# A change to a kernel

A Trainium2 kernel in raw Bass. Each change is traced through the code before it is run; then its result is given, and at the end why.

## The inputs

From the reference program:

~~~python
kernel_name = 'mk_decoder_postln_d1_seqx_r2_3d63c7'
~~~

The reference program's inputs, by name, type and shape:

~~~text
x: float32 [8, 512, 512]
ctx_1024: float32 [8, 512, 512]
itok_Sx12_0_8189: int32 [512, 12]
mask_Sx12_bk0: bool [512, 12]
L0_attn_W_qkv: float32 [1536, 512]
L0_attn_b_qkv: float32 [1536]
L0_xattn_Wq: float32 [512, 512]
L0_xattn_Wk: float32 [512, 512]
L0_xattn_Wv: float32 [512, 512]
L0_xattn_Wo: float32 [512, 512]
L0_xattn_bo: float32 [512]
L0_ffn_w1: float32 [512, 2048]
L0_ffn_b1: float32 [2048]
L0_ffn_w2: float32 [2048, 512]
L0_ffn_b2: float32 [512]
~~~

## The kernel

This version passes the check below. Parts that the changes do not touch are left out, as marked.

~~~python
from contextlib import ExitStack
import numpy as np
import concourse.bass as bass
from concourse import mybir
F32 = mybir.dt.float32
F16 = mybir.dt.float16
I32 = mybir.dt.int32
U8 = mybir.dt.uint8
ALU = mybir.AluOpType
ACT = mybir.ActivationFunctionType
AX = mybir.AxisListType
P = 128
B = 8
T = 512
D = 512
H = 16
DH = D // H
TT = T // P
# ... lines 19 to 23 left out
NN = 12
GN = 2
NG = NN // GN
SLOTS = 8
# ... lines 28 to 30 left out
SCALE = float(DH) ** -0.5
START = 1
HIDE = -1e30
Q_UP, K_UP = 64.0, 16.0
W_UP = 64.0
ROW_SCALE = 4096.0
ONES = DH
VW = DH + 1
SIDE = 64
M_ROW = 3 * DH
KS = M_ROW + 2
GROUP = 16
PAIRS = H // 2
STEPS = TT * H // 2
PER_CHUNK = STEPS // KC
E_LAG = 12
V_LAG = E_LAG + 2
# ... lines 48 to 67 left out
V_FIRST = {0: 0, 1: 1, 2: 2, 3: 3}
def aux_items(d, first, last):
    own = (("v0", V_FIRST[d]),) if first and d in V_FIRST else ()
    return own + tuple(item for item in AUX_AT.get(d, ()) if not (last and item[0] in ("qk", "v")))
# ... lines 72 to 76 left out
    before = 2 * KC if first else len(aux_order(True, False)) + 2 * KC - len(aux_order(False, False))
# ... lines 78 to 86 left out
def out_turn(d, first, tail):
    return d % TT == V_LAG % TT and not (first and d < V_LAG + TT) and not (tail and d > V_LAG)
def misc_order(first, tail):
    return [(kind, d) for d in range(TAIL if tail else STEPS) for kind, turn in (("max", max_turn), ("out", out_turn))
            if turn(d, first, tail)]
def misc_number(b, kind, d, first, tail):
    before = 0 if first else len(misc_order(True, False)) + (b - 1) * len(misc_order(False, False))
    return before + misc_order(first, tail).index((kind, d))
RT = TT // 2
RW = RT * P
TURNS = 6
# ... lines 98 to 104 stand in the diff
POOL_V_GROUPS = (3, 4, 5)
DVE_V_GROUPS = tuple(g for g in range(NG) if g not in POOL_V_GROUPS)
def decoder_layer(nc, x, xT, ctxT, idx, mask, wqkvT, bqk, bv, wkT, wvT, wqT, woT, bo, w1, b1, w2, b2,
                  rope, node_scale, ident_in, out):
    outer = ExitStack()
    with outer:
        def alloc(stack):
            sems = []
            def sb(name, shape, dt=F32):
                return stack.enter_context(nc.sbuf_tensor(name, shape, dt))
            def sem(name):
                sems.append(stack.enter_context(nc.semaphore(name)))
                return sems[-1]
            return sb, sem, sems
        sb, sem, _ = alloc(outer)
# ... lines 120 to 130 left out
        def row(v):
            return v.rearrange("(a n) -> a n", a=1).to_broadcast((P, v.shape[0]))
        with ExitStack() as stack:
            sb, sem, sems = alloc(stack)
            rows_ps = stack.enter_context(nc.psum_tensor("rows_ps", [P, 2, T], F32))
            e_ps = stack.enter_context(nc.psum_tensor("e_ps", [P, 2, T], F32))
            AUX = [stack.enter_context(nc.psum_tensor(f"aux{i}", [P, T], F32)) for i in range(2)]
            O = stack.enter_context(nc.psum_tensor("o_ps", [P, T], F32))
            MB = stack.enter_context(nc.psum_tensor("misc_ps", [P, T], F32))
# ... lines 140 to 156 left out
            q_stack = sb("q_stack", [KS, H, T], F16)
            k_stack = sb("k_stack", [KS, H, T], F16)
            v_sb = sb("v_sb", [P, 2, TT, H, VW])
# ... lines 160 to 204 left out
            def _(sp):
# ... lines 206 to 238 left out
                def stack_heads(b, c):
                    sp.wait_ge(bounced[c % 2], START + 32 * (2 * b + c // 2 + 1))
                    stand_alone(sp)
                    if not (isinstance(b, int) and b == 0):
                        sp.wait_ge(e_ready, START + (b - 1) * STEPS + PER_CHUNK * (c + 1))
                        stand_alone(sp)
                    for dst, qk, parts in ((q_stack, 0, (0, 0, 1)), (k_stack, 1, (0, 1, 0))):
                        for i, part in enumerate(parts):
                            sp.dma_start(dst[i * DH:(i + 1) * DH, KC * c:KC * c + KC, :],
                                         qk_dram[c, part, qk].rearrange("(j p) t -> p j t", p=DH))\
# ... lines 249 to 269 left out
                def iteration(b, first=False, last=False, tail=False):
                    for d in range(TAIL if tail else STEPS):
# ... lines 272 to 302 left out
                        if d == X_LOAD and not last and not (isinstance(b, int) and b == B - 2):
# ... lines 304 to 328 left out
            def _(pe):
                def take(number):
                    if not (isinstance(number, int) and number < 2):
# ... lines 332 to 334 left out
                def project(o, which, w, i):
                    f = slice(i * P, (i + 1) * P)
                    for c in range(KC):
                        for k, (x_part, w_part) in enumerate(((in_hi, w_hi), (in_lo, w_hi), (in_hi, w_lo))):
                            mm = pe.matmul(o[:], w_part[:, w, c, f], x_part[:, which, c, :],
                                           start=c + k == 0, stop=c == KC - 1 and k == 2)
                    mm.then_inc(aux_ready, 1)
                def project_v(o, t):
                    for c in range(KC):
                        for k, (x_part, w_part) in enumerate(((in_hi, w_hi), (in_hi, w_lo), (in_lo, w_hi))):
                            mm = pe.matmul(o[:], x_part[:, 0, c, t * P:(t + 1) * P], w_part[:, 2, c, :],
                                           start=c + k == 0, stop=c == KC - 1 and k == 2)
                    mm.then_inc(aux_ready, 1)
                def turn_tree(o, b, t):
# ... lines 349 to 351 left out
                    for f in range(KC):
                        mm = pe.transpose(o[:, f * P:(f + 1) * P], kvT[:, f, n * P:(n + 1) * P], ident[:])
                    mm.then_inc(aux_ready, 1)
# ... lines 355 to 374 left out
                def iteration(b, par, first=False, last=False, tail=False):
                    for d in range(TAIL if tail else STEPS):
                        if not tail:
# ... lines 378 to 381 left out
                            for i in range(2):
                                qt = 2 * (d % 2) + i
                                mm = pe.matmul(rows_ps[:, i, :], q_stack[0:M_ROW, h, qt * P:(qt + 1) * P],
                                               k_stack[0:M_ROW, h, :], start=True, stop=True)
                            mm.then_inc(rows_scored, 1)
# ... lines 387 to 394 left out
                        if v_step(d, first, tail):
                            pair, kt = divmod((d - V_LAG) % STEPS, TT)
                            slot = par if d >= V_LAG else 1 - par
# ... lines 398 to 400 left out
                            for side in range(2):
                                mm = pe.matmul(O[side * SIDE:side * SIDE + VW, :],
                                               v_sb[:, slot, kt, 2 * pair + side, :],
                                               probsT[:, (d - V_LAG) % TT, side, :], start=kt == 0, stop=kt == TT - 1)
                            mm.then_inc(pair_done if kt == TT - 1 else probs_used, 1)
                        if e_step(d, first, tail):
                            pair, kt = divmod((d - E_LAG) % STEPS, TT)
# ... lines 408 to 410 left out
                            for side in range(2):
                                mm = pe.matmul(e_ps[:, side, :], k_stack[:, 2 * pair + side, kt * P:(kt + 1) * P],
                                               q_stack[:, 2 * pair + side, :], start=True, stop=True)
                            mm.then_inc(e_ready, 1)
                        if out_turn(d, first, tail):
                            pe.wait_ge(misc_free, START + misc_number(b, "out", d, first, tail))
                            pe.wait_ge(pair_copied, START + b * PAIRS + (d - V_LAG - TT) // TT + 1)
                            for t in range(TT):
                                mm = pe.transpose(MB[:, t * P:(t + 1) * P], oT[:, t * P:(t + 1) * P], ident[:])
                            mm.then_inc(misc_ready, 1)
# ... lines 421 to 439 left out
            def _(act):
                def split(which, number):
                    act.wait_ge(in_loaded, START + number * 16 + 16)
                    act.activation(in_hi[:, which], in_sb[:], ACT.Copy).then_inc(in_hi_done, 1)
                def split_w(j):
                    act.wait_ge(w_loaded[j], START + 16)
                    act.activation(w_hi[:, j], W_STAGE[j], ACT.Copy, scale=W_UP).then_inc(w_hi_done, 1)
# ... lines 447 to 449 left out
                def raw_of(src, i, turned):
                    act.wait_ge(rot_done, START + turned - 1)
                    c = (i % 2) * KC + i // 2
                    act.activation(raw[:, i % 2, :], src, ACT.Identity, scale=1.0 / W_UP, bias=bqk_sb[:, c:c + 1])\
# ... lines 454 to 467 left out
                def copy_aux(b, par, kind, i, first, last):
# ... lines 469 to 471 left out
                    elif kind == "kv":
                        act.activation(kvT[:, i % KC, 0:T], src, ACT.Copy, scale=1.0 / W_UP).then_inc(aux_free, 1)
                    elif kind == "tree":
                        act.wait_ge(kv_stored[i % NAT], START + b * (16 * 2 * NT // NAT) + 16 * (i // NAT))
                        if i < NT:
                            act.activation(kv_nat[:, i % NAT, :], src, ACT.Copy, scale=scale_sb[:, i:i + 1])\
                                .then_inc(aux_free, 1)
                        else:
                            act.activation(kv_nat[:, i % NAT, :], src, ACT.Copy).then_inc(aux_free, 1)
                    else:
                        slot = par if kind == "v0" else 1 - par
                        act.activation(v_sb[:, slot, i, :, 0:DH], src.rearrange("p (h d) -> p h d", h=H),
                                       ACT.Copy, scale=1.0 / W_UP).then_inc(aux_free, 1)
                def iteration(b, par, first=False, last=False, tail=False):
                    for d in range(TAIL if tail else STEPS):
# ... lines 487 to 489 left out
                        if v_step(d, first, tail) and (d - V_LAG) % TT == TT - 1:
                            pair = (d - V_LAG) // TT
                            act.wait_ge(pair_done, START + b * PAIRS + pair + 1)
# ... lines 493 to 496 left out
                            act.activation(oT[:], O[:], ACT.Copy).then_inc(pair_copied, 1)
                        if e_step(d, first, tail):
                            act.wait_ge(e_ready, START + b * STEPS + d - E_LAG + 1)
                            act.activation(probsT[:, (d - E_LAG) % TT, :, :], e_ps[:], ACT.Exp, scale=1.0 / (Q_UP * K_UP))\
# ... lines 501 to 509 left out
                        if d in W1_SPLIT:
# ... lines 511 to 513 left out
                            act.activation(w1_in[:], w1_in[:], ACT.Copy, scale=W_UP).then_inc(w1_hi_done, 1)
                            act.wait_ge(w1_hi_done, START + 2 * n + 1)
                            act.activation(w1_hi[:], w1_in[:], ACT.Copy).then_inc(w1_hi_done, 1)
# ... lines 517 to 525 left out
            def _(dve):
                dve.memset(O[:], 0.0).then_inc(filled, 1)
# ... lines 528 to 530 left out
                def split_w(j):
                    dve.wait_ge(w_hi_done, START + j + 1)
                    dve.scalar_tensor_tensor(out=w_lo[:, j], in0=W_STAGE[j], scalar=W_UP, in1=w_hi[:, j],
                                             op0=ALU.mult, op1=ALU.subtract).then_inc(w_split, 1)
                swap = [i ^ 1 for i in range(32)]
                def rotate(b, i, number):
# ... lines 537 to 541 left out
                    if not (isinstance(n, int) and n == 0):
# ... lines 543 to 545 left out
                    dve.tensor_tensor(ro, r, cos, ALU.mult).then_inc(rope_step, 1)
                    dve.wait_ge(rope_step, START + 3 * n + 1)
                    dve.tensor_tensor(sh, sh, sin, ALU.mult).then_inc(rope_step, 1)
                    dve.wait_ge(rope_step, START + 3 * n + 3)
                    dve.tensor_tensor(ro, ro, sh, ALU.add).then_inc(rot_done, 1)
# ... lines 551 to 561 left out
                def norm_apply(b, t):
                    dve.wait_ge(rstd_ready, START + b * TT + t + 1)
                    dve.tensor_scalar(xb[:, t, :], xb[:, t, :], mean_var[:, t % 2, 0:1],
                                      rstd[:, t % 2:t % 2 + 1], ALU.subtract, ALU.mult).then_inc(x1_ready, 1)
                def iteration(b, first=False, last=False, tail=False):
                    for d in range(TAIL if tail else STEPS):
# ... lines 568 to 572 left out
                        if max_turn(d, first, tail):
# ... lines 574 to 576 left out
                            dve.tensor_scalar(max_hi[:], MB[0:GROUP, 0:P], 1.0 / ROW_SCALE, None, ALU.mult)\
                                .then_inc(max_hi_done, 1)
                            dve.wait_ge(max_hi_done, START + n + 1)
                            dve.scalar_tensor_tensor(out=max_lo[:], in0=MB[0:GROUP, 0:P], scalar=1.0 / ROW_SCALE,
                                                     in1=max_hi[:], op0=ALU.mult, op1=ALU.subtract)\
# ... lines 582 to 588 left out
                        if out_turn(d, first, tail):
# ... lines 590 to 592 left out
                            pair = MB[:].rearrange("p (t s w) -> p t s w", t=TT, s=2)
                            dve.wait_ge(misc_free, START + misc_number(b, "out", d, first, tail))
                            dve.reciprocal(inv_sum[:].unsqueeze(3), pair[:, :, :, ONES:ONES + 1])\
# ... lines 596 to 600 left out
                            cols = attn[:].rearrange("p t (h d) -> p t h d", h=H)[:, :, h:h + 2, :]
                            dve.tensor_tensor(cols, pair[:, :, :, 0:DH],
                                              inv_sum[:].unsqueeze(3).to_broadcast([P, TT, 2, DH]),
                                              ALU.mult).then_inc(misc_free, 1)
# ... lines 605 to 625 left out
            def _(pool):
# ... lines 627 to 635 left out
                def tree(b, kv, number):
                    pool.wait_ge(aux_free, START + number + 1)
                    src, n = 0, T
                    for level in range(LEVELS):
                        if level:
                            pool.wait_ge(tree_level, START + (b * 2 + kv) * LEVELS + level)
                        pool.tensor_tensor(kvT[:, :, src + n:src + n + n // 2], kvT[:, :, src:src + n:2],
                                           kvT[:, :, src + 1:src + n:2], ALU.add).then_inc(tree_level, 1)
                        src, n = src + n, n // 2
                def add_residual(b, t):
                    pool.wait_ge(xb_ready, START + b * TT + TT)
                    pool.tensor_tensor(xb[:, t, :], attn[:, t, :], xb[:, t, :], ALU.add).then_inc(res_ready, 1)
                def rstd_of(b, t):
# ... lines 649 to 652 left out
                    pool.tensor_scalar(var_eps[:], mean_var[:, t % 2, 1:2], EPS, None, ALU.add)\
# ... lines 654 to 657 left out
                def iteration(b, first=False, last=False, tail=False):
                    for d in range(TAIL if tail else STEPS):
# ... lines 660 to 682 left out
                        if d == X_ROWS_BIAS:
                            pool.wait_ge(x_loaded, START + b * 16 + 16)
                            for t in range(TT):
                                pool.tensor_tensor(xb[:, t, :], xb[:, t, :], bv_sb[:], ALU.add).then_inc(xb_ready, 1)
# ... lines 687 to 693 left out
                pool.wait_ge(late_loaded, START + LATE)
                pool.wait_ge(pad_filled, START + 1)
                pool.wait_ge(rstd_part, START + 1)
                iteration(0, first=True)
                with pool.Fori(0, (B - 4) // 2) as i:
                    iteration(2 * i + 1)
                    iteration(2 * i + 2)
                iteration(B - 3)
                iteration(B - 2)
                iteration(B - 1, last=True)
                iteration(B, tail=True)
# ... lines 705 to 711 stand in the diff
            wo_sb = sb("wo_sb", [P, KC, D])
            b1_sb = sb("b1_sb", [P, WC])
            bias_in = sb("bias_in", [2, 2, D])
            bias_hi = sb("bias_hi", [2, 2, D], F16)
            bias_lo = sb("bias_lo", [2, 2, D], F16)
            bias_rows = sb("bias_rows", [2, 2, D], F16)
            ones_rows = sb("ones_rows", [2, P], F16)
            idx_in = sb("idx_in", [P, TT, NN], I32)
            idx_f = sb("idx_f", [P, TT, NN])
            idx_t = sb("idx_t", [P, TT, NN])
            idx_rows = sb("idx_rows", [P, TT, NN], I32)
            mask_in = sb("mask_in", [P, TT, NN // 4], I32)
            hide = sb("hide", [P, TT, NN])
            nb = sb("nb", [P, SLOTS, GN, 2 * D])
            own = sb("own", [P, 2 * D])
            logits = sb("logits", [P, 2, NN + 1, H])
            top = sb("top", [P, H])
            weights = sb("weights", [P, NN + 1, H])
            total = sb("total", [P, H])
            o_sb = sb("o_sb", [P, 2, D])
# ... lines 732 to 738 left out
            hid = sb("hid", [P, 2, RW])
# ... lines 740 to 742 left out
            rstd = sb("rstd2", [P, 4])
            shift_by = sb("shift_by", [P, 4])
            half = sb("half2", [P, 1])
            consts2, idx_loaded, w_loaded = sem("consts2"), sem("idx_loaded"), sem("w_loaded")
            CONSTS2 = 16 * 4
            WEIGHTS = 16 * 3
            idx_step, idx_ready, hide_ready = sem("idx_step"), sem("idx_ready"), sem("hide_ready")
            bias_step, wo_loaded = sem("bias_step"), sem("wo_loaded")
            gathered = [sem(f"gathered{i}") for i in range(SLOTS)]
            own_loaded, res_loaded = sem("own_loaded"), sem("res_loaded")
# ... lines 753 to 759 stand in the diff
            x2_part, x2_stats, x2_rstd, x2_ready = sem("x2_part"), sem("x2_stats"), sem("x2_rstd"), sem("x2_ready")
            y_part, y_stats, y_rstd, y_ready = sem("y_part"), sem("y_stats"), sem("y_rstd"), sem("y_ready")
            x2_step, y_step = sem("x2_step"), sem("y_step")
            h_psum, h_ready = sem("h_psum"), sem("h_ready")
            mlp_ready, acc_copied, y_added = sem("mlp_ready"), sem("acc_copied"), sem("y_added")
            x2_split = sem("x2_split")
            out_stored = [sem("out_stored0"), sem("out_stored1")]
            def round_of(b, lt):
                return b * 2 + lt // RT
            def is_first(b, lt):
                return isinstance(b, int) and b == 0 and lt < RT
            def is_last(b, lt):
                return isinstance(b, int) and b == B - 1 and lt >= RT
# ... lines 773 to 787 left out
            def slot(lt, g):
                return (lt * NG + g) % SLOTS
            def fills(b, lt, g):
                return b * (TT * NG // SLOTS) + (lt * NG + g) // SLOTS + 1
            def weights_ps(lt):
                return Q[lt % RT][:, 0:(NN + 1) * H].rearrange("p (n h) -> p n h", h=H)
            block = stack.enter_context(nc.Block())
            @block.sync
            def _(sp):
                for s in sems:
                    if s not in gathered:
                        sp.sem_inc(s, START)
                def load_x1(b, lt):
                    if not is_first(b, lt):
                        before = (b, lt - RT) if lt >= RT else (b - 1, lt + RT)
                        sp.wait_ge(turn_ready, START + turn_of(*before, "q") + 1)
                        stand_alone(sp)
                    sp.dma_start(x1_in[:, lt % 2, :],
                                 x1_dram[bass.ds(b, 1), lt * P:(lt + 1) * P, :].rearrange("a p d -> p (a d)"))\
# ... lines 807 to 813 stand in the diff
                    sp.wait_ge(out_added, START + b * TT + lt)
                    stand_alone(sp)
                    sp.dma_start(x1_res[:],
                                 x1_dram[bass.ds(b, 1), lt * P:(lt + 1) * P, :].rearrange("a p d -> p (a d)"))\
                        .then_inc(res_loaded, 16)
                def store(b, half):
                    for lt in tiles(half):
                        sp.wait_ge(y_ready, START + b * TT + lt + 1)
                        stand_alone(sp)
                        sp.dma_start(out[bass.ds(b, 1), lt * P:(lt + 1) * P, :].rearrange("a p d -> p (a d)"),
                                     y_sb[:, lt, :]).then_inc(out_stored[half], 16)
                def round_moves(b, half, ahead):
# ... lines 826 to 838 left out
                    if not (isinstance(b, int) and b * 2 + half < 2):
# ... lines 840 to 845 left out
                for i, v in enumerate((bo, b2)):
                    sp.dma_start(bias_in[:, i, :], v.rearrange("(a n) -> a n", a=1).to_broadcast((2, D)))\
# ... lines 848 to 854 left out
                sp.wait_ge(k_sum, START + NG + 1)
# ... lines 856 to 869 left out
                store(B - 1, 0)
                store(B - 1, 1)
                for s in out_stored:
                    sp.wait_ge(s, START + 16 * B * RT)
            @block.tensor
            def _(pe):
                def turn(number, tile):
                    pe.wait_ge(turn_copied, START + number)
                    for f in range(KC):
                        mm = pe.transpose(TURN[:, f * P:(f + 1) * P], tile[:, f * P:(f + 1) * P], ident[:])
                    mm.then_inc(turn_ready, 1)
# ... lines 881 to 887 stand in the diff
                        pb, pl = last_tile(*last_tile(b, lt - 1))
                        pe.wait_ge(x2_split, START + pb * TT + pl + 1)
                    pe.wait_ge(x1_loaded[lt % 2], START + b * (16 * TT // 2) + 16 * (lt // 2 + 1))
                    turn(turn_of(b, lt, "q"), x1_in[:, lt % 2, :])
                def turn_x2(b, lt):
                    pe.wait_ge(x2_ready, START + b * TT + lt + 1)
                    turn(turn_of(b, lt, "x"), x2[:, lt, :])
                def project_out(b, lt):
                    pe.wait_ge(turn_copied, START + turn_of(b, lt, "o") + 1)
                    pe.wait_ge(out_added, START + b * TT + lt)
                    pe.matmul(PROJ[:], ones_rows[:], bias_rows[:, 0, :], start=True, stop=False)
                    for c in range(KC):
                        mm = pe.matmul(PROJ[:], actT[:, ACT_SLOT["o", lt % RT], c, :], wo_sb[:, c, :],
                                       start=False, stop=c == KC - 1)
                    mm.then_inc(proj_ready, 1)
                def project_query(b, lt):
                    pe.wait_ge(turn_copied, START + turn_of(b, lt, "q") + 1)
                    if not is_first(b, lt):
                        pe.wait_ge(v_mul_dve, START + (b * TT + lt - 1) * len(DVE_V_GROUPS))
                    for c in range(KC):
                        mm = pe.matmul(Q[lt % RT][:], actT[:, ACT_SLOT["q", lt % RT], c, :], wq_sb[:, c, :],
                                       start=c == 0, stop=c == KC - 1)
                    mm.then_inc(q_ready, 1)
                def hidden(b, half, c):
# ... lines 912 to 918 stand in the diff
                def mlp_out(b, half, c):
                    pe.wait_ge(h_ready, START + (b * 2 + half) * WC + c + 1)
                    if c == 0:
                        pe.wait_ge(acc_copied, START + (b * 2 + half) * RT)
                    for i in range(RT):
                        if c == 0:
                            pe.matmul(ACC[i][:], ones_rows[:], bias_rows[:, 1, :], start=True, stop=False)
                        mm = pe.matmul(ACC[i][:], hid[:, c % 2, i * P:(i + 1) * P], w2_sb[:, c, :],
                                       start=False, stop=c == WC - 1)
                    if c == WC - 1:
                        mm.then_inc(mlp_ready, 1)
                def mlp(b, half, attend, more):
                    ab, ah = next_round(b, half)
                    qb, qh = next_round(ab, ah)
                    first, second = ah * RT, ah * RT + 1
                    pe.wait_ge(x2_split, START + b * TT + half * RT + RT)
                    hidden(b, half, 0)
                    for c in range(1, WC):
                        hidden(b, half, c)
                        if attend and c == OUT_AT[0]:
                            turn_out(ab, first)
                        if more and c == QUERY_AT[0]:
                            turn_query(qb, qh * RT)
                        if attend and c == X2_AT[0]:
                            turn_x2(ab, first)
                        if more and c == QUERY_AT[1]:
                            turn_query(qb, qh * RT + 1)
                        if attend and c == OUT_AT[1]:
                            turn_out(ab, second)
                        if attend and c == X2_AT[1]:
                            turn_x2(ab, second)
                        mlp_out(b, half, c - 1)
                        if attend and c == OUT_AT[0]:
                            project_out(ab, first)
                        if more and c == QUERY_AT[0]:
                            project_query(qb, qh * RT)
                        if more and c == QUERY_AT[1]:
                            project_query(qb, qh * RT + 1)
                        if attend and c == OUT_AT[1]:
                            project_out(ab, second)
# ... lines 959 to 980 left out
                mlp(B - 1, 1, False, False)
            @block.scalar
            def _(act):
                act.wait_ge(consts2, START + CONSTS2)
                act.activation(bias_hi[:], bias_in[:], ACT.Copy).then_inc(bias_step, 1)
                def turned(b, lt, kind):
                    act.wait_ge(turn_ready, START + turn_of(b, lt, kind) + 1)
                    act.activation(actT[:, ACT_SLOT[kind, lt % RT]].rearrange("p c t -> p (c t)"), TURN[:], ACT.Copy)\
                        .then_inc(turn_copied, 1)
                def turned_x2(b, lt):
                    act.wait_ge(turn_ready, START + turn_of(b, lt, "x") + 1)
# ... lines 992 to 997 stand in the diff
                                   logits[:, lt % 2].rearrange("p n h -> p (n h)"), ACT.Exp, scale=SCALE)\
                        .then_inc(exp_done, 1)
                def x2_apply(b, lt):
                    s = lt % 2
                    act.wait_ge(x2_rstd, START + b * TT + lt + 1)
                    act.activation(x2[:, lt, :], x2[:, lt, :], ACT.Identity, scale=rstd[:, s:s + 1],
                                   bias=shift_by[:, s:s + 1]).then_inc(x2_ready, 1)
                def y_apply(b, half):
                    for lt in tiles(half):
                        s = 2 + lt % 2
                        act.wait_ge(y_rstd, START + b * TT + lt + 1)
                        act.activation(y_sb[:, lt, :], y_sb[:, lt, :], ACT.Identity, scale=rstd[:, s:s + 1],
                                       bias=shift_by[:, s:s + 1]).then_inc(y_ready, 1)
                def copy_acc(b, half):
                    act.wait_ge(mlp_ready, START + b * 2 + half + 1)
                    act.wait_ge(out_stored[half], START + b * (16 * RT))
                    for lt in tiles(half):
                        act.activation(y_sb[:, lt, :], ACC[lt % RT][:], ACT.Copy).then_inc(acc_copied, 1)
                def mlp(b, half, attend, more):
                    ab, ah = next_round(b, half)
                    qb, qh = next_round(ab, ah)
                    first, second = ah * RT, ah * RT + 1
                    after_first = not (isinstance(b, int) and b * 2 + half == 0)
                    if after_first:
# ... lines 1022 to 1028 stand in the diff
                            turned(ab, first, "o")
                        if more and c == QUERY_AT[0]:
                            turned(qb, qh * RT, "q")
                        if attend and c == EXP_AT[0]:
                            exponentials(ab, second)
                        if attend and c == APPLY_AT[0]:
                            x2_apply(ab, first)
                        if attend and c == X2_AT[0]:
                            turned_x2(ab, first)
                        if more and c == QUERY_AT[1]:
                            turned(qb, qh * RT + 1, "q")
                        if attend and c == OUT_AT[1]:
                            turned(ab, second, "o")
                        if more and c == EXP_AT[1]:
                            exponentials(qb, qh * RT)
                        if attend and c == APPLY_AT[1]:
# ... lines 1045 to 1061 stand in the diff
                turned_x2(0, 1)
                mlp(0, 0, True, True)
                with act.Fori(0, B - 2) as b:
                    mlp(b, 1, True, True)
                    mlp(b + 1, 0, True, True)
                mlp(B - 2, 1, True, True)
                mlp(B - 1, 0, True, False)
                mlp(B - 1, 1, False, False)
                y_apply(B - 1, 0)
                copy_acc(B - 1, 1)
                y_apply(B - 1, 1)
            @block.vector
            def _(dve):
                def key_sums(b, lt, groups):
                    n = b * TT + lt
                    q = Q[lt % RT][:]
                    dve.wait_ge(q_ready, START + n + 1)
                    def multiply(g):
                        if g < NG:
                            dve.wait_ge(gathered[slot(lt, g)], (16 * GN) * fills(b, lt, g))
                            kk = nb[:, slot(lt, g), :, 0:D]
                            dve.tensor_tensor(kk, kk, q.unsqueeze(1).to_broadcast([P, GN, D]), ALU.mult)\
                                .then_inc(k_mul, 1)
                        else:
                            dve.wait_ge(own_loaded, START + n * 16 + 16)
                            dve.tensor_tensor(own[:, 0:D], own[:, 0:D], q, ALU.mult).then_inc(k_mul, 1)
                    def reduce(g):
                        dve.wait_ge(k_mul, START + n * (NG + 1) + g + 1)
                        if g < NG:
                            dve.tensor_reduce(logits[:, lt % 2, g * GN:(g + 1) * GN, :],
                                              nb[:, slot(lt, g), :, 0:D].rearrange("p n (h d) -> p n h d", h=H),
                                              AX.X, ALU.add).then_inc(k_sum, 1)
                        else:
                            dve.tensor_reduce(logits[:, lt % 2, NN, :], own[:, 0:D].rearrange("p (h d) -> p h d", h=H),
                                              AX.X, ALU.add).then_inc(k_sum, 1)
                    multiply(groups[0])
                    for g in groups[1:]:
                        multiply(g)
                        reduce(g - 1)
                    reduce(groups[-1])
                def shift(b, lt):
                    n = b * TT + lt
                    lg = logits[:, lt % 2]
                    dve.wait_ge(k_sum, START + n * (NG + 1) + NG + 1)
                    dve.tensor_tensor(lg[:, 0:NN, :], lg[:, 0:NN, :],
                                      hide[:, lt, :].unsqueeze(2).to_broadcast([P, NN, H]), ALU.add)\
# ... lines 1108 to 1111 left out
                    dve.tensor_tensor(lg, lg, top[:].unsqueeze(1).to_broadcast([P, NN + 1, H]), ALU.subtract)\
                        .then_inc(shifted, 1)
                def normalise(b, lt):
                    n = b * TT + lt
                    dve.wait_ge(exp_done, START + n + 1)
                    dve.tensor_reduce(total[:], weights[:].rearrange("p n h -> p h n"), AX.X, ALU.add)\
                        .then_inc(norm_step, 1)
                    dve.wait_ge(norm_step, START + n * 3 + 1)
                    dve.reciprocal(total[:], total[:]).then_inc(norm_step, 1)
                    dve.wait_ge(norm_step, START + n * 3 + 2)
                    shares = total[:].unsqueeze(1).to_broadcast([P, NN + 1, H])
                    dve.tensor_tensor(weights_ps(lt), weights[:], shares, ALU.mult).then_inc(norm_step, 1)
# ... lines 1124 to 1130 stand in the diff
                        dve.wait_ge(gathered[slot(lt, g)], (16 * GN) * fills(b, lt, g))
# ... lines 1132 to 1158 stand in the diff
                    n, s = b * TT + lt, lt % 2
                    if not (isinstance(b, int) and b == 0):
                        dve.wait_ge(y_added, START + n - TT + 1)
                    if not (isinstance(b, int) and b == 0 and lt < 2):
                        dve.wait_ge(x2_ready, START + n - 1)
                    dve.wait_ge(res_loaded, START + n * 16 + 16)
                    dve.wait_ge(proj_ready, START + n + 1)
                    dve.tensor_tensor(x2[:, lt, :], PROJ[:], x1_res[:], ALU.add).then_inc(out_added, 1)
                    dve.wait_ge(out_added, START + n + 1)
                    dve.bn_stats(stats[:, s, :], x2[:, lt, :]).then_inc(x2_part, 1)
                    dve.wait_ge(x2_part, START + n + 1)
                    stand_alone(dve)
                    dve.bn_aggr(mean_var[:, s, :], stats[:, s, :]).then_inc(x2_stats, 1)
                def split_x2(b, lt):
                    dve.wait_ge(turn_copied, START + turn_of(b, lt, "x") + 1)
                    dve.tensor_tensor(x2T_lo[:, :, lt * P:(lt + 1) * P],
                                      TURN[:].rearrange("p (c t) -> p c t", c=KC),
                                      x2T_hi[:, :, lt * P:(lt + 1) * P], ALU.subtract).then_inc(x2_split, 1)
                def y_sums(b, half):
                    for lt in tiles(half):
                        n, s = b * TT + lt, 2 + lt % 2
                        if not (isinstance(b, int) and b == 0 and lt < 2):
# ... lines 1181 to 1186 left out
                def attention(b, half, more):
                    for lt in tiles(half):
                        has_last = not (isinstance(b, int) and b == 0 and lt == 0)
                        key_sums(b, lt, tuple(range(KEYS_AHEAD, NG + 1)))
# ... lines 1191 to 1197 left out
                        def between():
                            if has_last:
                                split_x2(*last_tile(b, lt))
                            if lt % RT == 1 and not (isinstance(b, int) and b == 0):
# ... lines 1202 to 1207 left out
                dve.tensor_scalar(idx_t[:], idx_f[:], 0.0, float(NODES), ALU.is_lt, ALU.mult).then_inc(idx_step, 1)
                dve.wait_ge(idx_step, START + 2)
                dve.tensor_tensor(idx_f[:], idx_f[:], idx_t[:], ALU.add).then_inc(idx_step, 1)
                dve.wait_ge(idx_step, START + 3)
                dve.tensor_scalar(idx_f[:], idx_f[:], 0.0, float(NODES - 1), ALU.max, ALU.min).then_inc(idx_step, 1)
                dve.tensor_scalar(hide[:], mask_in[:].bitcast(U8), HIDE, None, ALU.mult).then_inc(hide_ready, 1)
                dve.wait_ge(bias_step, START + 2)
                dve.tensor_tensor(bias_lo[:], bias_in[:], bias_hi[:], ALU.subtract).then_inc(bias_step, 1)
                dve.tensor_scalar(bias_rows[:], bias_hi[:], ident[0:2, 0:1], None, ALU.mult).then_inc(bias_step, 1)
                dve.wait_ge(bias_step, START + 4)
                dve.scalar_tensor_tensor(out=bias_rows[:], in0=bias_lo[:], scalar=ident[0:2, 1:2], in1=bias_rows[:],
                                         op0=ALU.mult, op1=ALU.add).then_inc(bias_step, 1)
# ... lines 1220 to 1233 left out
            def _(pool):
                def gather(b, i):
                    if i >= TT * NG:
                        b, i = b + 1, i - TT * NG
                    lt, g = i // NG, i % NG
                    if not (isinstance(b, int) and b == 0 and i < SLOTS):
                        pool.wait_ge(o_part, START + summed(b, i - SLOTS))
                        stand_alone(pool)
                    for k in range(GN):
                        at = g * GN + k
                        pool.indirect_dma_start(nb[:, slot(lt, g), k, :], None, kv_flat,
                                                bass.IndirectOffsetOnAxis(idx_rows[:, lt, at:at + 1], 0))\
                            .then_inc(gathered[slot(lt, g)], 16)
# ... lines 1247 to 1253 stand in the diff
                    stand_alone(pool)
                    pool.tensor_scalar(idx_f[:, first:end, :], idx_f[:, first:end, :], float(FLAT), None, ALU.add)\
                        .then_inc(idx_step, 1)
                    pool.wait_ge(idx_step, START + n + 5)
                    stand_alone(pool)
                    pool.tensor_copy(idx_rows[:, first:end, :], idx_f[:, first:end, :]).then_inc(idx_ready, 1)
                    pool.wait_ge(idx_ready, START + n + 3)
                def weight_values(b, lt, groups):
                    pool.wait_ge(weights_ready, START + b * TT + lt + 1)
                    for g in groups:
                        pool.wait_ge(gathered[slot(lt, g)], (16 * GN) * fills(b, lt, g))
                        vv = nb[:, slot(lt, g), :, D:2 * D].rearrange("p n (h d) -> p n h d", h=H)
                        w = weights[:, g * GN:(g + 1) * GN, :].unsqueeze(3).to_broadcast([P, GN, H, DH])
                        pool.tensor_tensor(vv, vv, w, ALU.mult).then_inc(v_mul_pool, 1)
                def x2_rstd_of(b, lt):
# ... lines 1269 to 1271 left out
                    pool.tensor_scalar(var_eps[:, 0:1], mean_var[:, s, 1:2], EPS, None, ALU.add).then_inc(x2_step, 1)
# ... lines 1273 to 1276 left out
                    pool.tensor_scalar(shift_by[:, s:s + 1], mean_var[:, s, 0:1], rstd[:, s:s + 1], -1.0,
                                       ALU.mult, ALU.mult).then_inc(x2_rstd, 1)
                def y_rstds(b, half_):
                    for lt in tiles(half_):
# ... lines 1281 to 1283 left out
                        pool.tensor_scalar(var_eps[:, 1:2], mean_var[:, s, 1:2], EPS, None, ALU.add).then_inc(y_step, 1)
# ... lines 1285 to 1288 left out
                        pool.tensor_scalar(shift_by[:, s:s + 1], mean_var[:, s, 0:1], rstd[:, s:s + 1], -1.0,
                                           ALU.mult, ALU.mult).then_inc(y_rstd, 1)
                def y_adds(b, half_):
                    for lt in tiles(half_):
                        n = b * TT + lt
                        pool.wait_ge(acc_copied, START + n + 1)
                        pool.tensor_tensor(y_sb[:, lt, :], y_sb[:, lt, :], x2[:, lt, :], ALU.add).then_inc(y_added, 1)
                AHEAD = SLOTS - NG
                def attention(b, half_, more):
                    early = isinstance(b, int) and b == 0
                    for lt in tiles(half_):
# ... lines 1300 to 1304 left out
                        for k, i in enumerate(range((lt + 1) * NG + AHEAD, (lt + 2) * NG + AHEAD)):
                            if more or i < TT * NG:
# ... lines 1307 to 1330 left out
def rope_tables():
    freq = np.float32(1.0) / np.float32(10000.0) ** (np.arange(0, DH, 2, dtype=np.float32) / np.float32(DH))
    ang = (np.arange(T, dtype=np.float32)[:, None] * freq[None, :]).astype(np.float64)
    d = np.arange(P) % DH
# ... lines 1335 to 1366 left out
~~~

## The check

Each version is built for the chip and then run in the instruction-level simulator with its race detector on. The run must end, and the outputs must be finite and agree with the reference within bounds. A version can fail by a data race, a semaphore race, a deadlock, NaN or inf, wrong values, a read of memory that it has not written, or a refusal by the build. The simulator fills memory that was never written with NaN and refuses most reads of bytes that still belong to an earlier tile. The race detector takes semaphore waits and drains, with what follows from them, as order. Queue order serves between TensorE's matmuls and transposes, except in the row-tile case below; on another engine it does not order a compute instruction's write after an earlier compute instruction's read, whatever the distance. It also counts as data races, when nothing orders them, two engines on one PSUM bank and 32-partition quadrant, reads included; two matmuls from different row tiles of one tiling mode into one bank and quadrant; and two Pool instructions in which different Q7 cores both read or both write the same 16 partitions, the cores being counted from each operand's start partition. A wait on an engine's compute instruction covers its earlier compute instructions. Most reads of SBUF or PSUM bytes last written under another tensor's name are refused, padding included.

## Change 1, to the kernel above

~~~diff
--- before.py
+++ after.py
@@ -98,7 +98,8 @@
 TURN_PLACE = {("o", 0): 0, ("q", 0): 1, ("x", 0): 2, ("q", 1): 3, ("o", 1): 4, ("x", 1): 5}
 LAST_PLACE = {("o", 0): 0, ("x", 0): 1, ("o", 1): 2, ("x", 1): 3}
 ACT_SLOT = {("o", 0): 0, ("q", 0): 1, ("q", 1): 0, ("o", 1): 1}
-OUT_AT, QUERY_AT, EXP_AT, APPLY_AT, X2_AT = (2, 11), (3, 10), (4, 12), (5, 13), (6, 14)
+OUT_AT, QUERY_AT, EXP_AT, APPLY_AT, X2_AT = (1, 9), (2, 8), (4, 12), (5, 13), (6, 14)
+O_STEPS = 1 + NN
 BIAS_STEPS = 5
 KEYS_AHEAD = 2
 ROW_STEPS = 2
@@ -705,7 +706,8 @@
         with ExitStack() as stack:
             sb, sem, sems = alloc(stack)
             bank = [stack.enter_context(nc.psum_tensor(f"bank{i}", [P, 512], F32)) for i in range(8)]
-            TURN, PROJ, HB, ACC, Q = bank[0], bank[1], bank[2:4], bank[4:6], bank[6:8]
+            TURN, PROJ, O, ACC, Q = bank[0], bank[1], bank[3], bank[4:6], bank[6:8]
+            HB = [bank[2][:, i * RW:(i + 1) * RW] for i in range(2)]
             w1_sb = [sb(f"w1_{part}_sb", [P, KC, WIDTH], F16) for part in ("hi", "lo")]
             w2_sb = sb("w2_sb", [P, WC, D])
             wq_sb = sb("wq_sb", [P, KC, D])
@@ -753,7 +755,8 @@
             k_mul, k_sum = sem("k_mul"), sem("k_sum")
             max_step, shifted, exp_done = sem("max_step"), sem("shifted"), sem("exp_done")
             norm_step, weights_ready = sem("norm_step"), sem("weights_ready")
-            v_mul_dve, v_mul_pool, v_pair, o_part = sem("v_mul_dve"), sem("v_mul_pool"), sem("v_pair"), sem("o_part")
+            v_mul_dve, v_mul_pool, o_part = sem("v_mul_dve"), sem("v_mul_pool"), sem("o_part")
+            o_copied = sem("o_copied")
             x1_loaded = [sem("x1_loaded0"), sem("x1_loaded1")]
             turn_ready, turn_copied = sem("turn_ready"), sem("turn_copied")
             proj_ready, q_ready, out_added = sem("proj_ready"), sem("q_ready"), sem("out_added")
@@ -807,7 +810,7 @@
                         .then_inc(x1_loaded[lt % 2], 16)
                 def load_own(b, lt):
                     if not (isinstance(b, int) and b == 0 and lt == 0):
-                        sp.wait_ge(o_part, START + (b * TT + lt - 1) * (NG + 1) + 1)
+                        sp.wait_ge(o_part, START + (b * TT + lt - 1) * O_STEPS + 1)
                         stand_alone(sp)
                     sp.dma_start(own[:], kv_flat[bass.ds(b * FLAT + lt * P, P), :]).then_inc(own_loaded, 16)
                 def load_res(b, lt):
@@ -881,7 +884,7 @@
                 def turn_out(b, lt):
                     if lt % RT == 1:
                         pe.wait_ge(x2_split, START + b * TT + lt)
-                    pe.wait_ge(o_part, START + (b * TT + lt + 1) * (NG + 1))
+                    pe.wait_ge(o_copied, START + b * TT + lt + 1)
                     turn(turn_of(b, lt, "o"), o_sb[:, lt % 2, :])
                 def turn_query(b, lt):
                     if not is_first(b, lt) and lt % RT == 1:
@@ -912,7 +915,7 @@
                     pe.wait_ge(h_ready, START + (b * 2 + half) * WC + max(c - 1, 0))
                     for k in range(KC):
                         for i, (w, x_part) in enumerate(((w1_sb[0], x2T_hi), (w1_sb[0], x2T_lo), (w1_sb[1], x2T_hi))):
-                            mm = pe.matmul(HB[c % 2][:, 0:RW], w[:, k, c * P:(c + 1) * P],
+                            mm = pe.matmul(HB[c % 2], w[:, k, c * P:(c + 1) * P],
                                            x_part[:, k, half * RW:(half + 1) * RW],
                                            start=k + i == 0, stop=k == KC - 1 and i == 2)
                     mm.then_inc(h_psum, 1)
@@ -992,6 +995,9 @@
                     act.activation(x2T_hi[:, :, lt * P:(lt + 1) * P],
                                    TURN[:].rearrange("p (c t) -> p c t", c=KC), ACT.Copy)\
                         .then_inc(turn_copied, 1)
+                def copy_o(b, lt):
+                    act.wait_ge(o_part, START + (b * TT + lt + 1) * O_STEPS)
+                    act.activation(o_sb[:, lt % 2, :], O[:], ACT.Copy).then_inc(o_copied, 1)
                 def exponentials(b, lt):
                     act.wait_ge(shifted, START + b * TT + lt + 1)
                     act.activation(weights[:].rearrange("p n h -> p (n h)"),
@@ -1022,7 +1028,7 @@
                         copy_acc(*last_round(b, half))
                     for c in range(WC):
                         act.wait_ge(h_psum, START + (b * 2 + half) * WC + c + 1)
-                        act.activation(hid[:, c % 2, :], HB[c % 2][:, 0:RW], ACT.Relu, scale=1.0 / W_UP,
+                        act.activation(hid[:, c % 2, :], HB[c % 2], ACT.Relu, scale=1.0 / W_UP,
                                        bias=b1_sb[:, c:c + 1])\
                             .then_inc(h_ready, 1)
                         if attend and c == OUT_AT[0]:
@@ -1045,17 +1051,23 @@
                             x2_apply(ab, second)
                         if attend and c == X2_AT[1]:
                             turned_x2(ab, second)
+                        if attend and c + 1 == OUT_AT[0]:
+                            copy_o(ab, first)
+                        if attend and c + 1 == OUT_AT[1]:
+                            copy_o(ab, second)
                     if after_first and attend:
                         y_apply(*last_round(b, half))
                 for lt in range(RT):
                     turned(0, lt, "q")
                 exponentials(0, 0)
+                copy_o(0, 0)
                 turned(0, 0, "o")
                 turned(0, RT, "q")
                 exponentials(0, 1)
                 x2_apply(0, 0)
                 turned_x2(0, 0)
                 turned(0, RT + 1, "q")
+                copy_o(0, 1)
                 turned(0, 1, "o")
                 exponentials(0, RT)
                 x2_apply(0, 1)
@@ -1124,7 +1136,6 @@
                     dve.tensor_tensor(weights[:], weights[:], shares, ALU.mult).then_inc(weights_ready, 1)
                 def values(b, lt, between):
                     n = b * TT + lt
-                    o = o_sb[:, lt % 2, :]
                     w_ps = weights_ps(lt)
                     dve.wait_ge(norm_step, START + n * 3 + 3)
                     def multiply(g):
@@ -1132,27 +1143,25 @@
                         vv = nb[:, slot(lt, g), :, D:2 * D].rearrange("p n (h d) -> p n h d", h=H)
                         w = w_ps[:, g * GN:(g + 1) * GN, :].unsqueeze(3).to_broadcast([P, GN, H, DH])
                         dve.tensor_tensor(vv, vv, w, ALU.mult).then_inc(v_mul_dve, 1)
-                    def pair(g):
+                    def accumulate(g, k):
+                        dve.wait_ge(o_part, START + n * O_STEPS + 1 + g * GN + k)
+                        dve.tensor_tensor(O[:], O[:], nb[:, slot(lt, g), k, D:2 * D], ALU.add).then_inc(o_part, 1)
+                    multiply(0)
+                    if not (isinstance(b, int) and b == 0 and lt == 0):
+                        dve.wait_ge(o_copied, START + n)
+                    dve.tensor_tensor(O[:].rearrange("p (h d) -> p h d", h=H),
+                                      own[:, D:2 * D].rearrange("p (h d) -> p h d", h=H),
+                                      w_ps[:, NN, :].unsqueeze(2).to_broadcast([P, H, DH]), ALU.mult)\
+                        .then_inc(o_part, 1)
+                    for g in range(NG):
                         if g in POOL_V_GROUPS:
                             dve.wait_ge(v_mul_pool, START + n * len(POOL_V_GROUPS) + POOL_V_GROUPS.index(g) + 1)
                         else:
                             dve.wait_ge(v_mul_dve, START + n * len(DVE_V_GROUPS) + DVE_V_GROUPS.index(g) + 1)
-                        v = nb[:, slot(lt, g), :, D:2 * D]
-                        dve.tensor_tensor(v[:, 0, :], v[:, 0, :], v[:, 1, :], ALU.add).then_inc(v_pair, 1)
-                    def accumulate(g):
-                        dve.wait_ge(v_pair, START + n * NG + g + 1)
-                        dve.wait_ge(o_part, START + n * (NG + 1) + g + 1)
-                        dve.tensor_tensor(o, o, nb[:, slot(lt, g), 0, D:2 * D], ALU.add).then_inc(o_part, 1)
-                    multiply(0)
-                    dve.tensor_tensor(o.rearrange("p (h d) -> p h d", h=H),
-                                      own[:, D:2 * D].rearrange("p (h d) -> p h d", h=H),
-                                      w_ps[:, NN, :].unsqueeze(2).to_broadcast([P, H, DH]), ALU.mult)\
-                        .then_inc(o_part, 1)
-                    for g in range(NG):
-                        pair(g)
+                        accumulate(g, 0)
                         if g + 1 in DVE_V_GROUPS:
                             multiply(g + 1)
-                        accumulate(g)
+                        accumulate(g, 1)
                         if g == 0:
                             between()
                 def x2_sum(b, lt):
@@ -1247,7 +1256,7 @@
                 def summed(b, i):
                     if i < 0:
                         b, i = b - 1, i + TT * NG
-                    return b * (TT * (NG + 1)) + i // NG * (NG + 1) + i % NG + 2
+                    return b * (TT * O_STEPS) + i // NG * O_STEPS + 1 + GN * (i % NG + 1)
                 def next_rows(b, first, end, step):
                     n = b * ROW_STEPS + step
                     pool.wait_ge(idx_ready, START + n + 2)
~~~

### Trace

1. The diff, hunk by hunk.
- `OUT_AT` becomes (1, 9), `QUERY_AT` (2, 8); new `O_STEPS = 1 + NN` = 13.
- Banks: `O` = `bank[3]`; `HB[0]` and `HB[1]` become columns 0:256 and 256:512 of `bank[2]` (RW = 2·128 = 256). Before, they were `bank[2]` and `bank[3]`.
- Semaphore `v_pair` goes, `o_copied` comes.
- `load_own`: the wait on `o_part` counts in `O_STEPS`.
- `turn_out`: waits on `o_copied` in place of `o_part`.
- `hidden`: the matmul writes `HB[c % 2]`.
- New ScalarE `copy_o`: `O` to `o_sb[:, lt % 2, :]`, increments `o_copied`.
- The Relu reads `HB[c % 2]`.
- `copy_o` is called at c = 0 and c = 8 in `mlp`, and twice in the prologue.
- `values`: sums into `O` in PSUM, 13 increments of `o_part` per tile; `pair` and its `v_pair` wait go.
- `summed`: recounted with `O_STEPS`.

2. Shapes and banks of `HB`. A bank tensor is [128, 512] fp32, 2 KiB per partition. `HB[0]` is bytes 0..1023 and `HB[1]` bytes 1024..2047 of bank 2, both on all 128 partitions, so all four quadrants. The matmul output is 256 columns wide, and the moving operand `x_part[:, k, half * RW:(half + 1) * RW]` is 256 wide: the shapes agree. The output fits in one bank.

3. Is the ScalarE read of one half of bank 2 ordered against the TensorE write of the other half? The lines are:
- TensorE, `hidden`: `pe.wait_ge(h_ready, START + (b * 2 + half) * WC + max(c - 1, 0))`, then the matmuls, then `mm.then_inc(h_psum, 1)`.
- ScalarE, `mlp`: `act.wait_ge(h_psum, START + (b * 2 + half) * WC + c + 1)`, then the Relu with `.then_inc(h_ready, 1)`.

4. Round b = 0, half = 0, both semaphores starting at START = 1.
- `hidden(0, 0, 0)` waits h_ready ≥ 1: met at once. It writes `HB[0]`; h_psum becomes 2.
- Relu c = 0 waits h_psum ≥ 2, reads `HB[0]`; h_ready becomes 2 on completion.
- `hidden(0, 0, 1)` waits h_ready ≥ 1 + max(0, 0) = 1: met at once. It writes `HB[1]`.
- In TensorE's `mlp` nothing stands between `hidden(b, half, 0)` and `hidden(b, half, c)` for c = 1: the second is the first statement of the loop. The first wait for h_ready ≥ 2 is in `mlp_out(b, half, 0)`, which comes after.
- Relu 0 is released by the last matmul of `hidden` 0, and its increment is not awaited before `hidden` 1. The two are unordered.

5. Middle and last trips. For c = 7, `hidden` waits h_ready ≥ base + 6, which covers Relus 0..5. `mlp_out(b, half, c - 1)` of the trip before (c = 6) waited base + 5 + 1, the same count. Relu 6 reads `HB[0]` while `hidden` 7 writes `HB[1]`. For c = WC − 1 the wait covers Relus up to WC − 3, and Relu WC − 2 remains open. Each trip therefore leaves Relu c − 1 unordered with `hidden` c. That overlap was harmless while the two buffers were banks 2 and 3.

6. The Trainium skill, "PSUM — Partial Sum Buffer", states that two engines on one bank and quadrant collide even at different addresses or disjoint columns, and that guarding has to go by bank and quadrant. The check counts two engines on one bank and quadrant as a data race. Steps 4 and 5 give a TensorE write and a ScalarE read of bank 2, all quadrants, with no semaphore between them. This is a data race in the first `mlp` call, independent of timing.

7. Written-bits in bank 2. The `start` matmul of `hidden` c clears the bits of the whole bank, not the data. Matmuls complete in program order, so group c − 1 has ended (`stop`) before group c begins. One group is open at a time and the sums stay right.

8. Legality of the new `O` operands. The first write has output `O` (PSUM, fp32), inputs `own` (SBUF) and `w_ps` (PSUM, bank 6 or 7): one PSUM tensor input. `accumulate` has `O[:]` (PSUM) and `nb` (SBUF): one PSUM input again. `copy_o` is a ScalarE read of PSUM. The multiply writes all 512 columns of `O` under the name `bank3` before any add reads them. No GpSimd instruction touches `O`. All operands are allowed.

9. Counts on `o_part`, n = b·4 + lt. The multiply brings it to 1 + 13n + 1. `accumulate(g, k)` waits 1 + 13n + 1 + 2g + k, which is the increment just before it. For n = 0: (0,0) waits 2, (0,1) waits 3, (5,1) waits 13 and leaves 14. `copy_o(0, 0)` waits 1 + 13 = 14, the full sum. For n = 31 the last add leaves 1 + 416 = 417, and `copy_o` waits 1 + 32·13 = 417. One engine increments in a chain, so each value has one source.

10. Reuse of `O`. The multiply of tile n waits `o_copied` ≥ 1 + n, that is n copies, tiles 0..n−1. For n = 1 the wait is 2, met by `copy_o(0, 0)`. VectorE and ScalarE never hold bank 3 together.

11. The removed `pair` carried the waits on `v_mul_pool` and `v_mul_dve`; both now stand at the head of the g loop, before `accumulate(g, 0)`. The multiply of group g writes both k slices, so `accumulate(g, 1)` is covered too. `summed(b, i)` for i = 0 gives 1 + 2 = 3, wait 4: after (0,1), which leaves 4. For i = 5 it gives 13, wait 14. For i = 6 it gives 13 + 1 + 2 = 16, wait 17, after (0,1) of tile 1. A slot is refilled only after both reads. `load_own` for n = 1 waits 1 + 0 + 1 = 2, the multiply that last reads `own`.

12. `o_sb` reuse. `copy_o` of tile n overwrites what the transposes of tile n − 2 read. ScalarE has earlier run `turned(…, "o")` for that tile, waiting on `turn_ready`, which the last transpose increments. `turn_out` waits `o_copied` ≥ 1 + n + 1, the copy of its own tile. Both directions are ordered.

13. Order of turns. TensorE with the new constants: o0 (c = 1), q0 (2), x0 (6), q1 (8), o1 (9), x1 (14), matching `TURN_PLACE`. `ACT_SLOT` 0 is reused by q1 after `project_out` at c = 1, slot 1 by o1 after `project_query` at c = 2. `copy_o` at c = 8 waits on VectorE's tile `second`, which needs `exponentials` at c = 4 and `x2_split` inputs from c = 6, all earlier on ScalarE. Part of VectorE's and Pool's `attention` order and TensorE's prologue are left out, so a wait cycle cannot be traced to the end; the printed lines show none.

14. Weighing. The build has no illegal operand to refuse (steps 2, 8). The counts of steps 9 to 12 close. A deadlock is not shown. The bank conflict of steps 4 to 6 is certain on every schedule and comes at c = 1 of `mlp(0, 0, True, True)`. The forecast is a data race on bank 2 between `hidden` 1 writing `HB[1]` and the Relu reading `HB[0]`.

Verdict before the run: it fails with a data race (chance of passing: 4 in 100).

### Result

The version failed with a data race.

~~~text
PsumBankConflict: PSUM bank conflict (core 0): Activation READ(bank2) and the earlier PE WRITE(bank2) both use PSUM bank 2, partitions 0-31, and nothing orders them: the earlier instruction is PE instruction #4338 and engine Activation is only synchronized with PE instructions through #4326.
Prior Instruction I-11422 :  PE Matmult out=[dt.float32@bank2_set+256:[[512, 128], [1, 256]]] in=[dt.float16@x2T_hi_set+1536:[[2048, 128], [1, 256]], dt.float16@w1_lo_sb_set+6272:[[8192, 128], [1, 128]]] start_tensor_calc=False stop_tensor_calc=True tile_size=(128, 128) tile_position=(0, 0)  update:S[h_psum]++1
Current Instruction I-12796 : ACT Activation wait:S[h_psum]>=2 out=[dt.float32@hid_set:[[512, 128], [1, 256]]] in=[dt.float32@bank2_set:[[512, 128], [1, 256]], dt.float32@b1_sb_set:[[16, 128], [1, 1]], 0.015625, 0] func=ActivationFunctionType.Relu  update:S[h_ready]++1
~~~

## Trying a fix

Steps 3 to 6 found it: PE I-11422 ends `hidden` 1 at `bank2_set+256`, while Activation I-12796, waiting only `h_psum` >= 2, reads `HB[0]`. All eight banks are named, so `hidden` c must instead wait for Relu c - 1.

~~~diff
--- before.py
+++ after.py
@@ -913,5 +913,5 @@
                     mm.then_inc(q_ready, 1)
                 def hidden(b, half, c):
-                    pe.wait_ge(h_ready, START + (b * 2 + half) * WC + max(c - 1, 0))
+                    pe.wait_ge(h_ready, START + (b * 2 + half) * WC + c)
                     for k in range(KC):
                         for i, (w, x_part) in enumerate(((w1_sb[0], x2T_hi), (w1_sb[0], x2T_lo), (w1_sb[1], x2T_hi))):
~~~

`hidden` c now starts after Relus 0 to c - 1, and Relu c already waits for `hidden` c, so bank 2 alternates. At c = 0 the count is unchanged. `mlp_out` of c - 1 needs the same count in the same trip; only turns stand between, and ScalarE consumes those after Relu c. No printed wait cycle arises. The remaining risk is a second fault in the moved turns or the left-out attention order. Chance of passing: 84 in 100.

The patched version passed the check.

The run confirms that the wait on `h_ready` with `+ c` orders TensorE and ScalarE on bank 2 and that the version runs to the end in the simulator; the patched version was not run on a chip. It cures the fault and keeps the whole change. It gives up the overlap of `hidden` c with Relu c − 1. "must instead wait" is too strong: another grouping of buffers over the banks is another place to mend.

## Why change 1 failed

The rule that decides the case comes from the Trainium skill, "PSUM — Partial Sum Buffer": two engines on one bank and quadrant collide even at disjoint columns. The wait with `max(c - 1, 0)` stands in the kernel before the change too; there `HB` was `bank[2:4]`, and two separate banks made the overlap safe. On a chip an overlap raises `PSUM_COLLISION` and the reader mostly gets wrong data (not run).

The trace in hindsight. Steps 4 to 6 decided it, and the message names their pair. One sentence of step 5 is too wide: "Each trip therefore leaves Relu c − 1 unordered with `hidden` c" does not hold for c = 2, 3, 9 and 10 in a call with `attend` and `more`, such as `mlp(0, 0, True, True)`. There `project_out` (trips 1 and 9) and `project_query` (trips 2 and 8) wait on `turn_copied` for a ScalarE copy that comes after the Relu of the same trip, and a wait on a compute instruction covers the engine's earlier compute instructions. The pair at c = 1 has no such wait before it, so the verdict stands. Step 13 rested on left-out lines of the `attention` loops and TensorE's prologue, and said so. The patched version keeps the new `OUT_AT`, `QUERY_AT`, `copy_o` and `o_part` counts, so its run to the end settles the wait-cycle doubt in the simulator. The build accepted the `O` operands of step 8. The trace named no second fault, and the patched run showed none.

To carry over. When two alternating PSUM buffers are packed into one bank to free another, check whether the producer's wait still lets TensorE write one half while ScalarE or VectorE reads the other. Disjoint columns of one bank and quadrant do not make that overlap safe.
